# Layered 16-head cross-attention with hi/lo float32r splitting and a grouped layer

A Trainium2 kernel in raw Bass, and a series of changes to it. Each change is traced through the code, then its result is given.

The kernel runs three attention layers of 16 heads, with a grouped 16-head layer after the first, as one instruction stream per engine ordered only by semaphores. In each layer's `q_phase` PE projects queries in 32 items of 512 columns, Activation and the vector engine write the high and low parts to the six staging slots `sth` and `stl`, and `sp` stores them to `dQ` and reloads them per head into `QS` and `QX`. For each head PE forms score tiles, a row of negated maxima passes through `mrow` into `QS`, and Activation writes the exponentials into the four slots of `P`. The vector engine and GpSimd add the tiles into `acc` for the row sums, PE accumulates the values, and Activation copies them into `Oraw`. The vector engine multiplies `Oraw` by the reciprocals in `R` into `On`, which the `output` matmuls project and `add_output` adds to `xacc`.

## The inputs

The reference program's inputs, by name, type and shape:

~~~text
x: float32 [1, 2048, 256]
ctx_2048: float32 [1, 1601, 512]
mask_S_fk1: float32 [2048]
mask_S_fk0: float32 [2048]
L0_xattn_Wq: float32 [256, 1024]
L0_xattn_Wk: float32 [512, 1024]
L0_xattn_Wv: float32 [512, 1024]
L0_xattn_Wo: float32 [1024, 256]
L0_xattn_bo: float32 [256]
L0_xattn_token_indices_A: int32 [2]
L0_xattn_token_indices_B: int32 [2]
L1_xattn_wq: float32 [256, 256]
L1_xattn_wk: float32 [512, 64]
L1_xattn_wv: float32 [512, 64]
L1_xattn_wo: float32 [256, 256]
L1_xattn_norm_w: float32 [256]
L2_xattn_Wq: float32 [256, 1024]
L2_xattn_Wk: float32 [512, 1024]
L2_xattn_Wv: float32 [512, 1024]
L2_xattn_Wo: float32 [1024, 256]
L2_xattn_bo: float32 [256]
L2_xattn_token_indices_A: int32 [2]
L2_xattn_token_indices_B: int32 [2]
L3_xattn_Wq: float32 [256, 1024]
L3_xattn_Wk: float32 [512, 1024]
L3_xattn_Wv: float32 [512, 1024]
L3_xattn_Wo: float32 [1024, 256]
L3_xattn_bo: float32 [256]
L3_xattn_token_indices_A: int32 [2]
L3_xattn_token_indices_B: int32 [2]
~~~

## The kernel

This version passes the check below. Parts that the changes do not touch are left out, as marked.

~~~python
from contextlib import ExitStack
import numpy as np
import concourse.bass as bass
from concourse import mybir
from concourse.alu_op_type import AluOpType as ALU
F32 = mybir.dt.float32
F32R = mybir.dt.float32r
I32 = mybir.dt.int32
ACT = mybir.ActivationFunctionType
AX = mybir.AxisListType
P128 = 128
BIG, HEADS, D = 3, 16, 64
GROUPS, D1 = 4, 16
ROUNDS = HEADS // GROUPS
NQ, NK, C, CC = 2048, 1601, 256, 512
PAIRS = HEADS // 2
QT, KT = NQ // P128, -(-NK // P128)
KREST = NK - (KT - 1) * P128
KP = NK + 1
KCH = [(0, 402), (402, 400), (802, 400), (1202, 400)]
JQ = NQ // 512
CT, CCT = C // P128, CC // P128
SUNITS = QT * len(KCH)
SUPPRESS, SCALE, EPS = 20.0, 0.125, 1e-5
NROWS = 5
NONE = 4096
SCALE1 = D1 ** -0.5
QD = 32
MROW = 3 * QD + D1
NP = 4
HU = KT * JQ
QITEMS = PAIRS * JQ
SROWS = D + 4
MXROW = SROWS
DVE_T = (1, 2)
POOL_T = range(3, KT)
NSTG = 6
QUADS = BIG * PAIRS // 4
NW = BIG * PAIRS + 2
GUNITS = KT * JQ
GSTEPS = range(0, KT - 2)
def rows_of(t):
    return KREST if t == KT - 1 else P128
def words(ap):
    return ap.bitcast(F32)
def part(n, j, parts=4):
    return range(n * j // parts, n * (j + 1) // parts)
# ... lines 48 to 53 left out
def share(tiles, j):
    return [tiles[i] for i in part(len(tiles), j)]
def q_tiles(q):
    first = 10
    return part(SUNITS, q - first, QITEMS - first) if q >= first else range(0)
# ... lines 59 to 62 left out
def takes_row(h, t, j):
    return t == KT - 2 and j == 0 and h + 1 < HEADS
def takes_sums(h, t):
    return t == 2 and h > 0
# ... lines 67 to 92 left out
RING = ring_order()
RING_AT = {k: i for i, k in enumerate(RING)}
DVE_AT = {}
# ... lines 96 to 105 left out
BEFORE = before_order()
BEFORE_AT = {k: i for i, k in enumerate(BEFORE)}
def attention_layers(nc, a):
    with ExitStack() as ctx:
        base = 16512
        def at(name, shape, offset, dt=F32):
            return nc.alloc_sbuf_tensor_at(name, shape, dt, offset=offset)
        def sem(name):
            return ctx.enter_context(nc.semaphore(name))
        def dram(name, shape):
            return nc.dram_tensor(name, shape, F32, kind="Internal").ap()
# ... lines 117 to 136 left out
        QS = [at(f"QS{b}", [128, NQ], o + 8192 * b, F32R) for b in range(3)]
        o += 3 * 8192
        QX = [at(f"QX{b}", [128, NQ], o + 8192 * b, F32R) for b in range(2)]
        o += 2 * 8192
        KS = [at(f"KS{b}", [128, KP], o + 6432 * b, F32R) for b in range(3)]
# ... lines 142 to 144 left out
        KX = [at(f"KX{b}", [128, KP], o + 6432 * b, F32R) for b in range(2)]
# ... lines 146 to 148 left out
        P = at("P", [128, NP, JQ, 512], o)
        xh = at("xh", [128, CT, NQ], o, F32R)
        xl = at("xl", [128, CT, NQ], o + 16384, F32R)
        PG = [at(f"PG{i}", [128, 512], o + 2048 * i) for i in range(16)]
# ... lines 153 to 163 left out
        R = at("R", [128, 2, 512], o + 8192)
# ... lines 165 to 203 left out
        KG = [KX[0], KX[1], KS[0], KS[1]]
        GQ = [QX[0], QX[1]]
        Q4hi, Q4lo = QS[0], QS[1]
        Z = Zs[:, 0, :]
        GR = R[:, 0, :]
# ... lines 209 to 215 left out
        def bank(name):
            return ctx.enter_context(nc.psum_tensor(name, [128, 512], F32))
        ST = [bank(f"ST{i}") for i in range(3)]
        SS = [bank(f"SS{i}") for i in range(3)]
        OA, OB = bank("OA"), bank("OB")
        OAB = [OA, OB]
        PB = ST + SS + [OA, OB]
        GST = ST + [SS[2]]
        GS = [SS[0], SS[1], OB]
        GB = [SS[0], SS[1], OA, OB]
        GOB, GZB = OA, OB
# ... lines 227 to 244 left out
        d_wq, d_wo, d_m = sem("d_wq"), [sem(f"d_wo{b}") for b in range(2)], sem("d_m")
        d_s = [sem(f"d_s{b}") for b in range(3)]
        d_x = [sem(f"d_x{b}") for b in range(2)]
        d_v = [sem(f"d_v{b}") for b in range(2)]
        d_q = [sem(f"d_q{i}") for i in range(NSTG)]
        act_xh, dve_xl = sem("act_xh"), sem("dve_xl")
        pe_q, act_qh, dve_ql = sem("pe_q"), sem("act_qh"), sem("dve_ql")
        pe_s, pe_m, pe_o, pe_z = sem("pe_s"), sem("pe_m"), sem("pe_o"), sem("pe_z")
        dve_ss, act_z = sem("dve_ss"), sem("act_z")
        dve_m = sem("dve_m")
        pe_st, act_p, pe_pv = sem("pe_st"), sem("act_p"), sem("pe_pv")
        dve_a, pool_a = sem("dve_a"), sem("pool_a")
        act_o, dve_r, dve_on = sem("act_o"), sem("dve_r"), sem("dve_on")
        dve_bo = sem("dve_bo")
        pe_out, dve_out, d_out = sem("pe_out"), sem("dve_out"), sem("d_out")
        gd_k, gd_wq, gd_wo = sem("gd_k"), sem("gd_wq"), sem("gd_wo")
        act_sq, pe_sq, dve_var = sem("act_sq"), sem("pe_sq"), sem("dve_var")
        dve_inv, act_rms, g_xq = sem("dve_inv"), sem("act_rms"), sem("g_xq")
        pool_ones, dve_sel = sem("pool_ones"), sem("dve_sel")
        gpe_q, gact_q, gdve_q = sem("gpe_q"), sem("gact_q"), sem("gdve_q")
        gpe_o, gdve_x = sem("gpe_o"), sem("gdve_x")
        gd_q = sem("gd_q")
# ... lines 267 to 272 left out
        gpool_on = sem("gpool_on")
        def wait(eng, s, value):
            if value > 0:
                eng.wait_ge(s, value)
        def wait_bank(eng, at):
# ... lines 278 to 280 left out
            if kind == "x":
                eng.wait_ge(act_set, n + 1)
            elif kind == "c":
                eng.wait_ge(dve_cl, n + 1 if n < KT - 1 else KT + 1)
# ... lines 285 to 292 left out
        def wait_ring(eng, at):
            if at < len(SS):
                return
            kind, n, i = RING[at - len(SS)]
            if kind == "z":
                eng.wait_ge(act_z, 2 * n + i + 1)
            else:
                eng.wait_ge(dve_ss, DVE_AT[kind, n, i])
        def wait_added(eng, H, t):
            if t == 0:
                t = 1
            if t in DVE_T:
                eng.wait_ge(dve_a, 2 * len(DVE_T) * H + 2 * (DVE_T.index(t) + 1))
            else:
                eng.wait_ge(pool_a, 2 * len(POOL_T) * H + 2 * (POOL_T.index(t) + 1))
        def k_stored(m):
            return 32 + 64 * (m // 2) if m % 2 == 0 else 64 * (m // 2)
        def slot(H, t):
            return (KT * H + t) % NP
        block = ctx.enter_context(nc.Block())
        @block.sync
        def _(sp):
# ... lines 315 to 330 left out
            def load_wv(u):
                sp.dma_start(wv_raw[u % 2][:, :, :], a["wv"][u, :, :, :]).then_inc(d_wv[u % 2], 16)
            def load_wq_raw(n):
                sp.dma_start(wq_raw[n % 2][:, :, :], a["wq"][n, :, :, :]).then_inc(d_wqr[n % 2], 16)
# ... lines 335 to 354 left out
            def store_k(m):
                b, parts = m % 2, (skh, skl)
                for r in range(2):
# ... lines 358 to 361 left out
                    if m == 0:
                        sp.dma_start(dKG[r, :, :], words(parts[r][b][:, :])).then_inc(d_k[b], 16)
                    else:
                        for e in range(2):
# ... lines 366 to 374 left out
            for qd in range(QUADS):
                if qd < BIG:
                    sp.wait_ge(dve_ext, qd + 1)
                    sp.dma_start(dExt[qd, 0:4, :], words(ext[1:NROWS, :])).then_inc(d_ext, 16)
                    sp.dma_start(dExt[qd, 4:5, :], words(ext[0:1, :])).then_inc(d_ext, 16)
                sp.wait_ge(act_v, KT * (qd + 1))
                for w in range(4):
                    sp.dma_start(dV[4 * qd + w, :, :, :], sv[:, w, :, :]).then_inc(d_sv, 16)
                for i in range(4):
# ... lines 384 to 389 left out
                    sp.wait_ge(dve_wq, n + 1)
                    sp.dma_start(dWq[n // PAIRS, 0, :, n % PAIRS, :, :], words(wqs_h[n % 2][:, :, :])).then_inc(d_wqo[n % 2], 16)
                    sp.dma_start(dWq[n // PAIRS, 1, :, n % PAIRS, :, :], words(wqs_l[n % 2][:, :, :])).then_inc(d_wqo[n % 2], 16)
                    if n + 2 < BIG * PAIRS:
                        load_wq_raw(n + 2)
# ... lines 395 to 402 left out
            def load_head_k(H):
                b, n = H % 3, H // 2
                sp.dma_start(words(KS[b][0:D, :]), dK[n, H % 2, 0, :, :]).then_inc(d_s[b], 16)
                sp.dma_start(words(KS[b][D:D + NROWS, :]), dExt[H // HEADS, :, :]).then_inc(d_s[b], 16)
                sp.dma_start(words(QS[b][D:SROWS, :]), dBias.rearrange("m r q -> (m r) q")).then_inc(d_s[b], 16)
            def load_head_kx(H):
                sp.dma_start(words(KX[H % 2][:, :]), dK[H // 2, H % 2, :, :, :].rearrange("r d k -> (r d) k"))\
                    .then_inc(d_x[H % 2], 16)
            def wait_q(H):
                for i in range(JQ):
                    n = JQ * (H // 2) + i
                    sp.wait_ge(d_q[n % NSTG], 32 * (n // NSTG + 1))
            def load_head_q(H):
                sp.dma_start(words(QS[H % 3][0:D, :]), dQ[H // 2, H % 2, 1, :, :]).then_inc(d_s[H % 3], 16)
            def load_head_qx(H):
                sp.dma_start(words(QX[H % 2][:, :]), dQ[H // 2, H % 2, :, :, :].rearrange("r d q -> (r d) q"))\
                    .then_inc(d_x[H % 2], 16)
            def load_v(n):
                sp.dma_start(Vp[n % 2][:, :, :], dV[n, :, :, :]).then_inc(d_v[n % 2], 16)
            def load_wo(n):
                sp.dma_start(wo[n % 2][:, :], a["wo"][n, :, :]).then_inc(d_wo[n % 2], 16)
            def max_row(H):
                sp.wait_ge(dve_ss, DVE_AT["m", H, 0])
                sp.dma_start(words(QS[H % 3][MXROW:MXROW + 1, :]).rearrange("o (t p) -> o t p", p=128),
                             words(mrow[:, :])).then_inc(d_m, 16)
            def q_phase(l):
                H0, n0 = l * HEADS, l * PAIRS
                wait(sp, pe_z, 2 * H0)
                for r, to in ((0, wqh), (1, wql)):
                    sp.dma_start(words(to[:, :, :, :]), dWq[l, r, :, :, :, :]).then_inc(d_wq, 16)
                wait(sp, pe_st, HU * H0)
                for H in range(H0, H0 + 3):
                    load_head_k(H)
                for H in range(H0, H0 + 2):
                    load_head_kx(H)
                wait(sp, pe_pv, KT * H0)
                for n in range(n0, n0 + 2):
                    load_v(n)
                wait(sp, pe_o, 8 * n0)
                for n in range(n0, n0 + 2):
                    load_wo(n)
                for q in range(QITEMS):
                    n = QITEMS * l + q
                    p, j, i = n0 + q // JQ, slice(q % JQ * 512, q % JQ * 512 + 512), n % NSTG
                    sp.wait_ge(act_qh, n + 1)
                    sp.dma_start(dQ[p, :, 1, :, j], words(sth[i][:, :])).then_inc(d_q[i], 16)
                    sp.wait_ge(dve_ql, n + 1)
                    sp.dma_start(dQ[p, :, 0, :, j], words(stl[i][:, :])).then_inc(d_q[i], 16)
                    if q == 6:
                        wait_q(H0)
                        for H in range(H0, H0 + 2):
                            load_head_q(H)
                            load_head_qx(H)
                    if q == 12:
                        wait_q(H0 + 2)
                        load_head_q(H0 + 2)
                max_row(H0)
            def head(l, h):
                H = l * HEADS + h
                if h + 1 < HEADS:
                    max_row(H + 1)
                sp.wait_ge(pe_st, HU * (H + 1))
                if h + 3 < HEADS:
                    load_head_k(H + 3)
                    wait_q(H + 3)
                    load_head_q(H + 3)
                if h + 2 < HEADS:
                    load_head_kx(H + 2)
                    wait_q(H + 2)
                    load_head_qx(H + 2)
                if h % 2 == 1 and h + 4 < HEADS:
                    sp.wait_ge(pe_pv, KT * (H + 1))
                    load_v(H // 2 + 2)
                if h % 2 == 1 and h >= 3 and h + 2 < HEADS:
                    sp.wait_ge(pe_o, 8 * (H // 2))
                    load_wo(H // 2 + 1)
            def stack(to, hi, lo, order, done):
                for i, r in enumerate(order):
                    rows = QD if i < 3 else D1
                    src = (hi, lo)[r]
                    sp.dma_start(words(to[i * QD:i * QD + rows, :]), src[0:rows, :]).then_inc(done, 16)
            def group_q(h):
                g = h % GROUPS
# ... lines 486 to 491 left out
            def group_max(h):
                sp.wait_ge(gdve_mrow, h + 1)
                sp.dma_start(words(GQ[h % 2][MROW:MROW + 1, :]).rearrange("o (t p) -> o t p", p=128),
                             words(mrow[:, :])).then_inc(gd_m, 16)
            def group_layer():
                sp.wait_ge(pe_st, HU * HEADS)
                sp.dma_start(gwq[:, :, :], a["gwq"][0, :, :, :]).then_inc(gd_wq, 16)
                sp.dma_start(gwo[:, :], a["gwo"][0, :, :]).then_inc(gd_wo, 16)
                sp.wait_ge(pool_ones, GROUPS)
                for g in range(GROUPS):
                    k = slice(g * QD, g * QD + QD)
                    stack(KG[g], dKG[0, k, :], dKG[1, k, :], (0, 0, 1, 1), gd_k)
                for h in range(HEADS):
                    group_q(h)
                    if h % GROUPS == 0 and h + GROUPS < HEADS:
                        sp.dma_start(gwq[:, :, :], a["gwq"][h // GROUPS + 1, :, :, :]).then_inc(gd_wq, 16)
                    group_max(h)
                    if h % GROUPS == 1 and h > GROUPS:
                        sp.wait_ge(gpe_o, 8 * (h // GROUPS))
                        sp.dma_start(gwo[:, :], a["gwo"][h // GROUPS, :, :]).then_inc(gd_wo, 16)
                sp.wait_ge(gdve_x, 8 * ROUNDS)
# ... lines 513 to 518 left out
            for t in range(0, QT, 4):
                sp.wait_ge(dve_out, t + 4)
                sp.dma_start(a["out"][t * 128:(t + 4) * 128, :].rearrange("(t p) c -> p t c", p=128),
                             x_out[:, t:t + 4, :]).then_inc(d_out, 16)
            sp.wait_ge(d_out, 16 * QT // 4)
        @block.gpsimd
        def _(gp):
            gp.memset(ident[:, :], 0.0).then_inc(pool_set, 1)
            gp.wait_ge(pool_set, 1)
            gp.affine_select(out=ident[:, :], in_=ident[:, :], compare_op=ALU.not_equal, fill=1.0, base=0,
                             pattern=[[-1, 128]], channel_multiplier=1).then_inc(pool_set, 1)
            gp.memset(ones[:, :], 1.0).then_inc(pool_set, 1)
            gp.iota(row_no[:, 0:1], [[0, 1]], base=0, channel_multiplier=1).then_inc(pool_set, 1)
            gp.wait_ge(pool_set, 4)
            gp.wait_ge(d_bias, 32)
            gp.memset(sv[64:128, :, KT - 1, :], 0.0).then_inc(pool_sv, 1)
            gp.wait_ge(pool_sv, 1)
            gp.wait_ge(act_g, 4)
            gp.memset(Vg[:, :, :].rearrange("p t (g d) -> p (t g) d", g=GROUPS)[:, :, D1:QD], 1.0).then_inc(pool_vg, 1)
            def head(H):
                for t in POOL_T:
                    k = rows_of(t)
                    for c in range(2):
                        q = slice(2 * c, 2 * c + 2)
                        out = acc[H % 2][0:k, q, :]
                        gp.wait_ge(act_p, HU * H + JQ * t + 2 * c + 2)
                        if t == POOL_T[0]:
                            gp.wait_ge(dve_a, 2 * len(DVE_T) * (H + 1) - 1 + c)
                        else:
                            gp.wait_ge(pool_a, 2 * len(POOL_T) * H + 2 * (t - 1 - POOL_T[0]) + c + 1)
                        gp.tensor_tensor(out, out, P[0:k, slot(H, t), q, :], ALU.add).then_inc(pool_a, 1)
            def group_divide(h):
                g = h % GROUPS
                gp.wait_ge(gdve_r, h + 1)
                if g == 0 and h > 0:
                    gp.wait_ge(gpe_o, 8 * (h // GROUPS))
                for j in range(JQ):
                    q = slice(j * QD, j * QD + QD)
                    gp.tensor_tensor(On[g * QD:g * QD + QD, j * 512:(j + 1) * 512], Oraw[q, h % 2, :], GR[q, :],
                                     ALU.mult).then_inc(gpool_on, 1)
            def group_layer():
                gp.wait_ge(pe_st, HU * HEADS)
                for k in KG:
                    gp.memset(words(k[3 * QD:4 * QD, :]), 1.0).then_inc(pool_ones, 1)
                for h in range(HEADS):
                    group_divide(h)
            for l in range(BIG):
                for h in range(HEADS):
                    head(l * HEADS + h)
                if l == 0:
                    group_layer()
        @block.tensor
        def _(pe):
            pe.wait_ge(pool_set, 4)
            pe.wait_ge(d_xin, 32)
            for i in range(QT // 2):
                at = BEFORE_AT["x", i, 0]
                wait_bank(pe, at)
                for k in range(4):
# ... lines 578 to 632 left out
            def transpose_max(H):
                at = RING_AT["m", H, 0]
                pe.wait_ge(dve_m, H + 1)
                wait_ring(pe, at)
                pe.transpose(SS[at % 3][0:QT, 0:128], negm[:, :], ident[:, :]).then_inc(pe_m, 1)
            def scores(H, t, j):
                n, k = HU * H + JQ * t + j, rows_of(t)
                if t == 0 and j == 0:
                    pe.wait_ge(d_x[H % 2], 32 * (H // 2 + 1))
                    pe.wait_ge(d_m, 16 * (H + 1))
                wait(pe, act_p, n - 2)
                bank, q = ST[n % 3][0:k, :], slice(j * 512, (j + 1) * 512)
                pe.matmul(bank, KX[H % 2][:, t * 128:t * 128 + k], QX[H % 2][:, q], start=True, stop=False)
                pe.matmul(bank, KS[H % 3][0:MXROW + 1, t * 128:t * 128 + k], QS[H % 3][0:MXROW + 1, q],
                          start=False, stop=True).then_inc(pe_st, 1)
            def values(H, t):
                k, e, n = rows_of(t), H % 2, H // 2
                if t == 0:
                    pe.wait_ge(d_v[n % 2], 16 * (n // 2 + 1))
                    wait(pe, act_o, 2 * H)
                pe.wait_ge(act_p, HU * H + JQ * t + JQ)
                for j in range(JQ):
# ... lines 655 to 658 left out
            def sums(H):
                pe.wait_ge(pool_a, 2 * len(POOL_T) * (H + 1))
                for c in range(2):
                    at = RING_AT["z", H, c]
                    wait_ring(pe, at)
                    for e in range(2):
                        last = pe.matmul(SS[at % 3][64 * e:64 * e + 64, :], ones[:, 0:64], acc[H % 2][:, 2 * c + e, :],
                                         start=True, stop=True)
                    last.then_inc(pe_z, 1)
            def output(n, i):
                at, ct, j = RING_AT["o", n, i], i % CT, i // CT
                if i == 0:
                    pe.wait_ge(d_wo[n % 2], 16 * (n // 2 + 1))
                if ct == 0:
                    pe.wait_ge(dve_on, 4 * (2 * n + 1) + j + 1)
                wait_ring(pe, at)
                pe.matmul(SS[at % 3][:, :], wo[n % 2][:, ct * 128:(ct + 1) * 128], On[:, j * 512:(j + 1) * 512],
                          start=True, stop=True).then_inc(pe_o, 1)
            def q_phase(l):
                H0 = l * HEADS
                wait(pe, act_p, HU * H0)
                pe.wait_ge(d_wq, 32 * (l + 1))
                for q in range(QITEMS):
                    n, p, j = QITEMS * l + q, q // JQ, slice(q % JQ * 512, q % JQ * 512 + 512)
                    if p == 0:
                        pe.wait_ge(dve_xl, JQ * l + q + 1)
                    if q >= 3:
                        pe.wait_ge(dve_ql, n - 2)
                    bank = ST[q % 3][:, :]
                    for ct in range(CT):
                        pe.matmul(bank, wqh[:, p, ct, :], xh[:, ct, j], start=ct == 0, stop=False)
                        pe.matmul(bank, wqh[:, p, ct, :], xl[:, ct, j], start=False, stop=False)
                        last = pe.matmul(bank, wql[:, p, ct, :], xh[:, ct, j], start=False, stop=ct == CT - 1)
                    last.then_inc(pe_q, 1)
                    for i in q_tiles(q):
                        s_tile(H0, i)
                transpose_max(H0)
                pe.wait_ge(dve_ql, QITEMS * (l + 1))
                for j in range(JQ):
                    scores(H0, 0, j)
            def head(l, h):
                H = l * HEADS + h
                for t in range(KT):
                    ahead, tiles = s_tiles(h, t)
                    for j in range(JQ):
                        if t + 1 < KT:
                            scores(H, t + 1, j)
                        elif h + 1 < HEADS:
                            scores(H + 1, 0, j)
                        if takes_row(h, t, j):
                            transpose_max(H + 1)
                        if o_item(h, t, j) is not None:
                            output(l * PAIRS + (h - 3) // 2, o_item(h, t, j))
                        for i in share(tiles, j):
                            s_tile(H + ahead, i)
                    values(H, t)
                    if takes_sums(h, t):
                        sums(H - 1)
            def end(l):
                sums(l * HEADS + HEADS - 1)
                for i in range(8):
                    output(l * PAIRS + PAIRS - 1, i)
# ... lines 721 to 727 left out
            def group_s(h, i):
                if i == 0:
                    pe.wait_ge(gd_q, 64 * (h + 1))
                    wait(pe, gdve_mrow, h)
                if i >= len(GS):
                    pe.wait_ge(gdve_s, h * SUNITS + i - len(GS) + 1)
# ... lines 734 to 792 left out
            def all_p(h):
                pe.wait_ge(gact_p, (h + 1) * GUNITS)
            def group_layer():
                pe.wait_ge(dve_ss, DVE_AT["o", PAIRS - 1, 7])
                for j in range(JQ):
                    pe.wait_ge(act_sq, j + 1)
                    for ct in range(CT):
                        last = pe.matmul(GB[j][:, :], ones[:, :], PG[2 * (j % 2) + ct][:, :],
                                         start=ct == 0, stop=ct == CT - 1)
                    last.then_inc(pe_sq, 1)
                pe.wait_ge(g_xq, 1)
                group_project(0)
                pe.wait_ge(pool_vg, 1)
                pe.wait_ge(gd_k, 16 * 4 * GROUPS)
                pe.wait_ge(dve_sel, 4)
                for i in range(SUNITS):
                    group_s(0, i)
                group_transpose_max(0)
                for h in range(HEADS):
                    if h % GROUPS == 3 and h + 1 < HEADS:
                        all_p(h - 1)
                        rnd = h // GROUPS + 1
                        group_project(rnd)
                        group_attend(h, lambda j: pe.wait_ge(gdve_q, 4 * rnd + j + 1))
                    else:
                        group_attend(h)
                    if h % GROUPS == 0 and h > 0:
                        all_p(h)
                        group_output(h // GROUPS - 1)
                all_p(HEADS - 1)
                group_output(ROUNDS - 1)
# ... lines 824 to 839 left out
        def _(act):
            def copy(out, in_):
                return act.activation(out, in_, ACT.Copy)
# ... lines 843 to 851 left out
            def split_wk(m):
                act.wait_ge(d_wk[m % 2], 16 * (m // 2 + 1))
                wait(act, pe_k, 4 * (m - 1))
                copy(wkh[m % 2][:, :, :], wk_raw[m % 2][:, :, :]).then_inc(act_wk, 1)
# ... lines 856 to 859 left out
            def split_wq(n):
                act.wait_ge(d_wqr[n % 2], 16 * (n // 2 + 1))
                wait(act, d_wqo[n % 2], 32 * (n // 2))
                copy(wqs_h[n % 2][:, :, :], wq_raw[n % 2][:, :, :]).then_inc(act_wq, 1)
            def take_k(m):
                for c, (o, w) in enumerate(KCH):
# ... lines 866 to 869 left out
                    else:
                        if c == 0 and m >= 2:
                            wait(act, d_k[m % 2], k_stored(m - 2))
                        copy(skh[m % 2][:, o:o + w], bank[:, 0:w]).then_inc(act_k, 1)
            for m in range(2):
# ... lines 875 to 888 left out
            for qd in range(QUADS):
                wait(act, d_sv, 64 * qd)
                for t in range(KT):
                    k = rows_of(t)
# ... lines 893 to 904 left out
            def exps(H, t):
                at = KT * H + t
                if at % (KT * HEADS) >= NP:
                    act.wait_ge(pe_pv, at - NP + 1)
                    wait_added(act, (at - NP) // KT, (at - NP) % KT)
                else:
                    act.wait_ge(pe_q, QITEMS * (H // HEADS + 1))
                for j in range(JQ):
                    n, k = HU * H + JQ * t + j, rows_of(t)
                    act.wait_ge(pe_st, n + 1)
                    act.activation(P[0:k, slot(H, t), j, :], ST[n % 3][0:k, :], ACT.Exp, scale=SCALE).then_inc(act_p, 1)
            def take_o(H):
                act.wait_ge(pe_pv, KT * (H + 1))
                for c in range(2):
                    if H % HEADS > 0:
                        act.wait_ge(dve_on, 4 * H - 2 + 2 * c)
                    copy(Oraw[:, c, :], OAB[c][:, :]).then_inc(act_o, 1)
            def take_z(H):
                for c in range(2):
                    act.wait_ge(pe_z, 2 * H + c + 1)
                    copy(Zs[:, c, :], SS[RING_AT["z", H, c] % 3][:, :]).then_inc(act_z, 1)
            def q_phase(l):
                H0 = l * HEADS
                wait(act, pe_pv, KT * H0)
                wait(act, pool_a, 2 * len(POOL_T) * H0)
                for j in range(JQ):
                    if l == 1:
                        act.wait_ge(gdve_x, 8 * (ROUNDS - 1) + 2 * j + 2)
                    elif l > 1:
                        act.wait_ge(dve_ss, DVE_AT["o", l * PAIRS - 1, 2 * j + 1])
                    q = slice(j * 512, j * 512 + 512)
                    copy(xh[:, :, q], xacc[:, :, q]).then_inc(act_xh, 1)
                for q in range(QITEMS):
                    n = QITEMS * l + q
                    act.wait_ge(pe_q, n + 1)
                    wait(act, d_q[n % NSTG], 32 * (n // NSTG))
                    copy(sth[n % NSTG][:, :], ST[q % 3][:, :]).then_inc(act_qh, 1)
                exps(H0, 0)
            def head(l, h):
                H = l * HEADS + h
                for t in range(KT):
                    if takes_sums(h, t - 1):
                        take_z(H - 1)
                    if t + 1 < KT:
                        exps(H, t + 1)
                    elif h + 1 < HEADS:
                        exps(H + 1, 0)
                take_o(H)
# ... lines 953 to 958 left out
            def group_take_z(h):
                act.wait_ge(gpe_z, h + 1)
                wait(act, gdve_r, h)
                copy(Z, GZB[:, :]).then_inc(gact_z, 1)
            def group_attend(h):
                for t in range(KT):
                    k = rows_of(t)
                    for j in range(JQ):
                        u = JQ * t + j
                        act.wait_ge(gpe_st, h * GUNITS + u + 1)
                        if u >= len(PG) or h > 0:
                            v = max(u - len(PG), -1) + 1
                            act.wait_ge(gpe_pv, h * KT + -(-v // JQ))
                        act.activation(PG[u % len(PG)][0:k, :], GST[j][0:k, :], ACT.Exp, scale=SCALE1).then_inc(gact_p, 1)
                act.wait_ge(gpe_pv, (h + 1) * KT)
                if h > 1:
                    act.wait_ge(gpool_on, 4 * (h - 1))
                elif h == 1:
                    act.wait_ge(gpe_z, 1)
                copy(Oraw[:, h % 2, :], GOB[:, :]).then_inc(gact_o, 1)
                group_take_z(h)
            def group_layer():
                act.wait_ge(dve_ss, DVE_AT["o", PAIRS - 1, 7])
                for j in range(JQ):
                    if j >= 2:
                        act.wait_ge(pe_sq, j - 1)
                    for ct in range(CT):
                        last = act.activation(PG[2 * (j % 2) + ct][:, :], xacc[:, ct, j * 512:(j + 1) * 512], ACT.Square)
                    last.then_inc(act_sq, 1)
                act.wait_ge(pe_sq, JQ)
                act.wait_ge(dve_inv, JQ)
                act.activation(On[:, :], On[:, :], ACT.Sqrt).then_inc(act_rms, 1)
                group_hi(0)
                for h in range(HEADS):
                    if h % GROUPS == 3 and h + 1 < HEADS:
                        group_hi(h // GROUPS + 1)
                    group_attend(h)
# ... lines 996 to 1003 left out
        def _(dve):
            dve.wait_ge(d_msk, 16)
            dve.tensor_scalar(msk[:, :], msk[:, :], -1.0, 1.0, ALU.mult, ALU.add).then_inc(dve_bias, 1)
            dve.wait_ge(dve_bias, 1)
            dve.tensor_scalar(msk[:, :], msk[:, :], -SUPPRESS / SCALE, None, ALU.mult).then_inc(dve_bias, 1)
            dve.wait_ge(dve_bias, 2)
            dve.tensor_copy(bias_h[:, :], msk[:, :]).then_inc(dve_bias, 1)
            dve.wait_ge(dve_bias, 3)
            dve.tensor_tensor(bias_l[:, :], msk[:, :], bias_h[:, :], ALU.subtract).then_inc(dve_bias, 1)
            for t in range(KT):
                bank, k = PB[BEFORE_AT["c", t, 0] % 8][:, :].rearrange("p (c k) -> p c k", c=CCT), rows_of(t)
                dve.wait_ge(act_set, QT // 2 + t + 1 + (t == KT - 1))
                q = slice(t * 128, t * 128 + k)
                dve.tensor_tensor(cl[:, :, q], bank[:, :, 0:k], ch[:, :, q], ALU.subtract).then_inc(dve_cl, 1)
            dve.tensor_tensor(cl[:, :, NK:KP], bank[:, :, KREST - 1:KREST], ch[:, :, NK:KP], ALU.subtract)\
                .then_inc(dve_cl, 1)
            def split_wk(m):
                dve.wait_ge(act_wk, m + 1)
                dve.tensor_tensor(wkl[m % 2][:, :, :], wk_raw[m % 2][:, :, :], wkh[m % 2][:, :, :], ALU.subtract)\
                    .then_inc(dve_wk, 1)
            def split_wv(u):
                dve.wait_ge(act_wv, u + 1)
                dve.tensor_tensor(wvl[:, :, u % 4, :], wv_raw[u % 2][:, :, :], wvh[:, :, u % 4, :], ALU.subtract)\
                    .then_inc(dve_wv, 1)
# ... lines 1028 to 1037 left out
            def key_rows(l):
                if l == 0:
# ... lines 1040 to 1044 left out
                    dve.wait_ge(dve_tok, 1)
                    dve.tensor_scalar(tok_add[:, :, :], tok[:, :, :], 0.0, float(NK), ALU.is_lt, ALU.mult).then_inc(dve_tok, 1)
                    dve.wait_ge(dve_tok, 2)
                    dve.tensor_tensor(tok[:, :, :], tok[:, :, :], tok_add[:, :, :], ALU.add).then_inc(dve_tok, 1)
# ... lines 1049 to 1054 left out
                dve.wait_ge(dve_tok, n + 2)
                dve.tensor_scalar(hit[:, :], hit[:, :], -1.0, 1.0, ALU.mult, ALU.add).then_inc(dve_tok, 1)
                dve.wait_ge(dve_tok, n + 3)
                dve.tensor_scalar(hit2[:, :], key[:, :], tok[:, l, 0:1], None, ALU.is_equal).then_inc(dve_tok, 1)
# ... lines 1059 to 1061 left out
                dve.wait_ge(dve_tok, n + 5)
                dve.tensor_tensor(hit2[:, :], hit2[:, :], hit[:, :], ALU.mult).then_inc(dve_tok, 1)
                dve.wait_ge(dve_tok, n + 6)
                wait(dve, d_ext, 32 * l)
                dve.tensor_scalar(ext[:, :], hit2[:, :], first_row[:, 0:1], None, ALU.add).then_inc(dve_ext, 1)
            for m in range(2):
# ... lines 1068 to 1085 left out
            def s_max(H, i):
                dve.wait_ge(pe_s, SUNITS * H + i + 1)
                w, c = KCH[i % len(KCH)][1], i % len(KCH)
                dve.tensor_reduce(mpart[H % 2][:, i // len(KCH), c:c + 1], SS[RING_AT["s", H, i] % 3][:, 0:w],
                                  AX.X, ALU.max).then_inc(dve_ss, 1)
            def head_max(H):
                dve.wait_ge(dve_ss, DVE_AT["s", H, SUNITS - 1])
                wait(dve, pe_m, H)
                dve.tensor_reduce(negm[:, :], mpart[H % 2][:, :, :], AX.X, ALU.max, negate=True).then_inc(dve_m, 1)
            def max_row(H):
                dve.wait_ge(pe_m, H + 1)
                wait(dve, d_m, 16 * H)
                dve.tensor_copy(mrow[:, :], SS[RING_AT["m", H, 0] % 3][0:QT, 0:128]).then_inc(dve_ss, 1)
            def add(H, t):
                for c in range(2):
                    q = slice(2 * c, 2 * c + 2)
                    out = acc[H % 2][:, q, :]
                    dve.wait_ge(act_p, HU * H + JQ * t + 2 * c + 2)
                    if t == 1:
                        wait(dve, pe_z, 2 * (H - 1))
                        dve.tensor_tensor(out, P[:, slot(H, 0), q, :], P[:, slot(H, 1), q, :], ALU.add).then_inc(dve_a, 1)
                    else:
                        dve.wait_ge(dve_a, 4 * H + c + 1)
                        dve.tensor_tensor(out, out, P[:, slot(H, t), q, :], ALU.add).then_inc(dve_a, 1)
            def reciprocals(H, piece):
                c, q = piece // 4, slice(piece % 4 * 128, piece % 4 * 128 + 128)
                dve.wait_ge(act_z, 2 * H + c + 1)
                dve.reciprocal(R[:, c, q], Zs[:, c, q]).then_inc(dve_r, 1)
            def divide(H, j):
                c, r, e = j // 2, slice(64 * (j % 2), 64 * (j % 2) + 64), H % 2
                dve.wait_ge(dve_r, 8 * H + 4 * c + 4)
                dve.wait_ge(act_o, 2 * H + c + 1)
                wait(dve, pe_o, 8 * (H // 2))
                dve.tensor_tensor(On[64 * e:64 * e + 64, j * 512:(j + 1) * 512], Oraw[r, c, :], R[r, c, :], ALU.mult)\
                    .then_inc(dve_on, 1)
            def add_output(n, i):
                dve.wait_ge(pe_o, 8 * n + i + 1)
                x = xacc[:, i % CT, i // CT * 512:i // CT * 512 + 512]
                dve.tensor_tensor(x, SS[RING_AT["o", n, i] % 3][:, :], x, ALU.add).then_inc(dve_ss, 1)
            def add_bias(l, i):
                x = xacc[:, i % CT, i // CT * 1024:i // CT * 1024 + 1024]
                dve.tensor_scalar(x, x, bo[:, l, i % CT:i % CT + 1], None, ALU.add).then_inc(dve_bo, 1)
            def q_phase(l):
                H0 = l * HEADS
                for j in range(JQ):
                    q = slice(j * 512, j * 512 + 512)
                    dve.wait_ge(act_xh, JQ * l + j + 1)
                    dve.tensor_tensor(xl[:, :, q], xacc[:, :, q], xh[:, :, q], ALU.subtract).then_inc(dve_xl, 1)
                for q in range(QITEMS):
                    n = QITEMS * l + q
                    dve.wait_ge(act_qh, n + 1)
                    dve.tensor_tensor(stl[n % NSTG][:, :], ST[q % 3][:, :], sth[n % NSTG][:, :], ALU.subtract)\
                        .then_inc(dve_ql, 1)
                    for i in q_tiles(q):
                        s_max(H0, i)
                head_max(H0)
                max_row(H0)
            def head(l, h):
                H = l * HEADS + h
                for t in range(KT):
                    ahead, tiles = s_tiles(h, t)
                    for j in range(JQ):
                        if takes_row(h, t, j):
                            max_row(H + 1)
                        if o_item(h, t, j) is not None:
                            add_output(l * PAIRS + (h - 3) // 2, o_item(h, t, j))
                        for i in share(tiles, j):
                            s_max(H + ahead, i)
                    if t == KT - 3 and h + 1 < HEADS:
                        head_max(H + 1)
                    if t in DVE_T:
                        add(H, t)
                    if h == 0 and 3 <= t < 7:
                        add_bias(l, t - 3)
                    if h > 0 and 3 <= t < 11:
                        reciprocals(H - 1, t - 3)
                    if h > 0 and t in (7, 8, 11, 12):
                        divide(H - 1, (7, 8, 11, 12).index(t))
            def end(l):
                H, n = l * HEADS + HEADS - 1, l * PAIRS + PAIRS - 1
                for c in range(2):
                    for piece in range(4 * c, 4 * c + 4):
                        reciprocals(H, piece)
                    for j in (2 * c, 2 * c + 1):
                        divide(H, j)
                for i in range(8):
                    add_output(n, i)
            def group_lo(rnd):
                for j in range(JQ):
                    q = slice(j * 512, (j + 1) * 512)
                    dve.wait_ge(gact_q, 4 * rnd + j + 1)
                    dve.tensor_tensor(Q4lo[:, q], GST[j][:, :], Q4hi[:, q], ALU.subtract).then_inc(gdve_q, 1)
            def group_s_max(h, i):
                w = KCH[i % len(KCH)][1]
                if i == 0:
                    wait(dve, gdve_m, h)
                dve.wait_ge(gpe_s, h * SUNITS + i + 1)
                dve.tensor_reduce(mpart[0][:, i // len(KCH), i % len(KCH):i % len(KCH) + 1], GS[i % len(GS)][:, 0:w],
                                  AX.X, ALU.max).then_inc(gdve_s, 1)
            def group_max(h):
                dve.wait_ge(gdve_s, (h + 1) * SUNITS)
                dve.tensor_reduce(negm[:, :], mpart[0][:, :, :], AX.X, ALU.max, negate=True).then_inc(gdve_m, 1)
                dve.wait_ge(gpe_m, h + 1)
                wait(dve, gd_m, 16 * h)
                dve.tensor_copy(mrow[:, :], SS[0][0:QT, 0:128]).then_inc(gdve_mrow, 1)
            def group_reciprocals(h):
                dve.wait_ge(gact_z, h + 1)
                wait(dve, gpool_on, 4 * h)
                dve.reciprocal(GR[:, :], Z[:, :]).then_inc(gdve_r, 1)
            def group_attend(h):
# ... lines 1196 to 1207 left out
            def group_layer():
                for j in range(GROUPS):
                    dve.tensor_scalar(sel[:, j * QD:(j + 1) * QD], ones[:, 0:QD], ident[:, j * QD + D1:j * QD + D1 + 1],
                                      None, ALU.mult).then_inc(dve_sel, 1)
                for j in range(JQ):
                    dve.wait_ge(pe_sq, j + 1)
                    dve.tensor_scalar(rawQ[:, j * 512:(j + 1) * 512], GB[j][:, :], 1.0 / C, EPS, ALU.mult, ALU.add)\
                        .then_inc(dve_var, 1)
                for j in range(JQ):
                    q = slice(j * 512, (j + 1) * 512)
                    dve.wait_ge(dve_var, j + 1)
                    dve.reciprocal(On[:, q], rawQ[:, q]).then_inc(dve_inv, 1)
                dve.wait_ge(act_rms, 1)
                dve.wait_ge(d_small, 64)
                for ct in range(CT):
                    last = dve.scalar_tensor_tensor(xq[:, ct, :], xacc[:, ct, :], nw[:, ct:ct + 1], On[:, :],
                                                    ALU.mult, ALU.mult)
                last.then_inc(g_xq, 1)
                group_lo(0)
                for i in range(SUNITS):
                    group_s_max(0, i)
                group_max(0)
                for h in range(HEADS):
                    if h % GROUPS == 3 and h + 1 < HEADS:
                        group_lo(h // GROUPS + 1)
                    group_attend(h)
                    if h % GROUPS == 0 and h > 0:
                        group_add(h // GROUPS - 1)
                group_add(ROUNDS - 1)
# ... lines 1237 to 1246 left out
def kernel(**inp):
# ... lines 1248 to 1257 left out
    for l, k in enumerate(big):
# ... lines 1259 to 1263 left out
        A, B = np.asarray(inp[k + "token_indices_A"]), np.asarray(inp[k + "token_indices_B"])
# ... lines 1265 to 1278 left out
    def vectors(v):
        return np.ascontiguousarray(v.reshape(BIG, CT, P128).transpose(0, 2, 1))
    wo = wo.reshape(BIG * PAIRS, 2 * D, C)
    arrays = {
# ... lines 1283 to 1292 left out
        "key": np.tile(np.minimum(np.arange(KP), NK - 1).astype(f), (NROWS, 1)),
    }
    nc = bacc.Bacc("TRN2", target_bir_lowering=False, num_devices=1)
    aps = {k: nc.dram_tensor(f"in_{k}", v.shape, mybir.dt.from_np(v.dtype), kind="ExternalInput").ap()
           for k, v in arrays.items()}
    aps["out"] = nc.dram_tensor("out", (NQ, C), F32, kind="ExternalOutput").ap()
# ... lines 1299 to 1302 left out
~~~

## The check

Each version is built for the chip and then run in the instruction-level simulator with its race detector on. The run must end, and the outputs must be finite and agree with the reference within bounds. A version can fail by a data race (a PSUM bank conflict among them), a semaphore race, a deadlock, NaN or inf, wrong values, a read of memory that it has not written, or a refusal by the build. The simulator fills memory that was never written with NaN and refuses most reads of bytes that still belong to an earlier tile.

## Change 1, to the kernel above

~~~diff
--- before.py
+++ after.py
@@ -411,7 +411,7 @@
             def wait_q(H):
                 for i in range(JQ):
                     n = JQ * (H // 2) + i
-                    sp.wait_ge(d_q[n % NSTG], 32 * (n // NSTG + 1))
+                    sp.wait_ge(d_q[n % NSTG], 64 * (n // NSTG + 1))
             def load_head_q(H):
                 sp.dma_start(words(QS[H % 3][0:D, :]), dQ[H // 2, H % 2, 1, :, :]).then_inc(d_s[H % 3], 16)
             def load_head_qx(H):
@@ -445,9 +445,11 @@
                     n = QITEMS * l + q
                     p, j, i = n0 + q // JQ, slice(q % JQ * 512, q % JQ * 512 + 512), n % NSTG
                     sp.wait_ge(act_qh, n + 1)
-                    sp.dma_start(dQ[p, :, 1, :, j], words(sth[i][:, :])).then_inc(d_q[i], 16)
+                    for e in range(2):
+                        sp.dma_start(dQ[p, e, 1, :, j], words(sth[i][e * D:e * D + D, :])).then_inc(d_q[i], 16)
                     sp.wait_ge(dve_ql, n + 1)
-                    sp.dma_start(dQ[p, :, 0, :, j], words(stl[i][:, :])).then_inc(d_q[i], 16)
+                    for e in range(2):
+                        sp.dma_start(dQ[p, e, 0, :, j], words(stl[i][e * D:e * D + D, :])).then_inc(d_q[i], 16)
                     if q == 6:
                         wait_q(H0)
                         for H in range(H0, H0 + 2):
@@ -937,7 +939,7 @@
                 for q in range(QITEMS):
                     n = QITEMS * l + q
                     act.wait_ge(pe_q, n + 1)
-                    wait(act, d_q[n % NSTG], 32 * (n // NSTG))
+                    wait(act, d_q[n % NSTG], 64 * (n // NSTG))
                     copy(sth[n % NSTG][:, :], ST[q % 3][:, :]).then_inc(act_qh, 1)
                 exps(H0, 0)
             def head(l, h):
~~~

Each staged query store is split into two DMAs of 64 partitions, one per head of the pair, and both `wait_q` and the wait in Activation's `q_phase` count 64 per item on `d_q`. Two things are to be checked: whether each half of `sth` and `stl` lands in the `dQ` rows of its head, and whether every wait on `d_q` matches the four stores made per item.

The store that is replaced wrote `dQ[p, :, 1, :, j]`, head first, from partitions 0 to 127 of `sth[i]`. With `D = 64`, `e = 0` now sends partitions 0-63 to `dQ[p, 0, 1, :, j]` and `e = 1` sends 64-127 to `dQ[p, 1, 1, :, j]`. The `stl` pair does the same for plane 0. Every byte goes to the row it had, which is where `load_head_q` and `load_head_qx` index by `H % 2`.

Each item now raises its `d_q` slot four times by 16, which is 64. `wait_q` asks for `64 * (n // NSTG + 1)`, all stores of item `n` and of the slot's earlier items. At `q == 6` it needs items 0-3 and at `q == 12` items 4-7, all issued by then.

Activation's `64 * (n // NSTG)` at `n = 6` is item 0's full 64, and the vector engine writes `stl` only behind `act_qh`. Item 6's stores follow `act_qh` at 7, so they cannot fill in for item 0's. Both waits count whole items.

Verdict: it passes the check.

Result: the version passed the check.

## Change 2, on top of change 1

~~~diff
--- before.py
+++ after.py
@@ -939,7 +939,7 @@
                 for q in range(QITEMS):
                     n = QITEMS * l + q
                     act.wait_ge(pe_q, n + 1)
-                    wait(act, d_q[n % NSTG], 64 * (n // NSTG))
+                    wait(act, d_q[n % NSTG], 32 * (n // NSTG))
                     copy(sth[n % NSTG][:, :], ST[q % 3][:, :]).then_inc(act_qh, 1)
                 exps(H0, 0)
             def head(l, h):
~~~

Activation's wait on `d_q` before refilling `sth` drops from 64 to 32 per earlier use of the slot, while each item is still stored by four DMAs. Two things are to be checked: whether all earlier reads of `sth` are complete when Activation overwrites it, and whether all earlier reads of `stl` are complete when the vector engine overwrites it behind `act_qh`.

In the version it starts from, an item raises its slot by 64: two stores of `sth[i]`, then two of `stl[i]`, 16 each. At `n = 6` Activation now asks `d_q[0]` for 32. Each store covers 64 partitions and runs on sixteen DMA engines that post +1 each. The Trainium skill's page "DMA: Bandwidth & Descriptors" states that completion is not FIFO per issuing engine and that an intermediate count does not tell which bytes have landed. Eight engines through all four stores give 32 while the other eight have finished none. The wait then passes with parts of `sth[0]` still unread, and `copy(sth[n % NSTG][:, :], ...)` overwrites them.

For `stl[0]`, the vector engine's only order behind the stores is `dve.wait_ge(act_qh, n + 1)`, which inherits Activation's 32. Even when that 32 is exactly the two `sth` stores, neither `stl` store need have finished reading.

So the awaited 32 can be met by either pair of stores or by a mixture, and both staging buffers can be overwritten while item 0 is being stored.

Verdict: it fails with a semaphore race.

Result: the version failed with a semaphore race.

~~~text
SemaphoreRace: Activation (I-32018) waits for semaphore $153 d_q0 >= 32, which can be met by SP (I-584) (incremented it to 16), SP (I-585) (incremented it to 32) and also by SP (I-587) (incremented it to 48), SP (I-588) (incremented it to 64): on hardware the wait may pass after either.
~~~

## Change 3, to the kernel above

This one passes the check and is taken as given; a later change starts from it.

~~~diff
--- before.py
+++ after.py
@@ -251,7 +251,7 @@
         pe_q, act_qh, dve_ql = sem("pe_q"), sem("act_qh"), sem("dve_ql")
         pe_s, pe_m, pe_o, pe_z = sem("pe_s"), sem("pe_m"), sem("pe_o"), sem("pe_z")
         dve_ss, act_z = sem("dve_ss"), sem("act_z")
-        dve_m = sem("dve_m")
+        dve_m, dve_mrow = sem("dve_m"), sem("dve_mrow")
         pe_st, act_p, pe_pv = sem("pe_st"), sem("act_p"), sem("pe_pv")
         dve_a, pool_a = sem("dve_a"), sem("pool_a")
         act_o, dve_r, dve_on = sem("act_o"), sem("dve_r"), sem("dve_on")
@@ -1096,6 +1096,7 @@
                 dve.wait_ge(pe_m, H + 1)
                 wait(dve, d_m, 16 * H)
                 dve.tensor_copy(mrow[:, :], SS[RING_AT["m", H, 0] % 3][0:QT, 0:128]).then_inc(dve_ss, 1)
+                dve.sem_inc(dve_mrow, 1)
             def add(H, t):
                 for c in range(2):
                     q = slice(2 * c, 2 * c + 2)
~~~

## Change 4, on top of change 1

~~~diff
--- before.py
+++ after.py
@@ -254,7 +254,7 @@
         dve_m = sem("dve_m")
         pe_st, act_p, pe_pv = sem("pe_st"), sem("act_p"), sem("pe_pv")
         dve_a, pool_a = sem("dve_a"), sem("pool_a")
-        act_o, dve_r, dve_on = sem("act_o"), sem("dve_r"), sem("dve_on")
+        act_o, dve_r, pool_on = sem("act_o"), sem("dve_r"), sem("pool_on")
         dve_bo = sem("dve_bo")
         pe_out, dve_out, d_out = sem("pe_out"), sem("dve_out"), sem("d_out")
         gd_k, gd_wq, gd_wo = sem("gd_k"), sem("gd_wq"), sem("gd_wo")
@@ -537,9 +537,21 @@
             gp.wait_ge(pool_sv, 1)
             gp.wait_ge(act_g, 4)
             gp.memset(Vg[:, :, :].rearrange("p t (g d) -> p (t g) d", g=GROUPS)[:, :, D1:QD], 1.0).then_inc(pool_vg, 1)
+            def divide(H, j):
+                c, r, e = j // 2, slice(64 * (j % 2), 64 * (j % 2) + 64), H % 2
+                gp.wait_ge(dve_r, 8 * H + 4 * c + 4)
+                gp.wait_ge(act_o, 2 * H + c + 1)
+                wait(gp, pe_o, 8 * (H // 2))
+                wait(gp, pool_on, 4 * H + j)
+                gp.tensor_tensor(On[64 * e:64 * e + 64, j * 512:(j + 1) * 512], Oraw[r, c, :], R[r, c, :], ALU.mult)\
+                    .then_inc(pool_on, 1)
             def head(H):
                 for t in POOL_T:
                     k = rows_of(t)
+                    if H % HEADS > 0 and t in (8, 9, 11, 12):
+                        gp.wait_ge(pool_a, 2 * len(POOL_T) * H + 2 * (t - POOL_T[0]))
+                        divide(H - 1, (8, 9, 11, 12).index(t))
+                        gp.wait_ge(pool_on, 4 * H - 3 + (8, 9, 11, 12).index(t))
                     for c in range(2):
                         q = slice(2 * c, 2 * c + 2)
                         out = acc[H % 2][0:k, q, :]
@@ -560,6 +572,7 @@
                                      ALU.mult).then_inc(gpool_on, 1)
             def group_layer():
                 gp.wait_ge(pe_st, HU * HEADS)
+                gp.wait_ge(pool_on, 4 * HEADS)
                 for k in KG:
                     gp.memset(words(k[3 * QD:4 * QD, :]), 1.0).then_inc(pool_ones, 1)
                 for h in range(HEADS):
@@ -567,6 +580,9 @@
             for l in range(BIG):
                 for h in range(HEADS):
                     head(l * HEADS + h)
+                gp.wait_ge(pool_a, 2 * len(POOL_T) * HEADS * (l + 1))
+                for j in range(JQ):
+                    divide(l * HEADS + HEADS - 1, j)
                 if l == 0:
                     group_layer()
         @block.tensor
@@ -672,7 +688,7 @@
                 if i == 0:
                     pe.wait_ge(d_wo[n % 2], 16 * (n // 2 + 1))
                 if ct == 0:
-                    pe.wait_ge(dve_on, 4 * (2 * n + 1) + j + 1)
+                    pe.wait_ge(pool_on, 4 * (2 * n + 1) + j + 1)
                 wait_ring(pe, at)
                 pe.matmul(SS[at % 3][:, :], wo[n % 2][:, ct * 128:(ct + 1) * 128], On[:, j * 512:(j + 1) * 512],
                           start=True, stop=True).then_inc(pe_o, 1)
@@ -919,7 +935,7 @@
                 act.wait_ge(pe_pv, KT * (H + 1))
                 for c in range(2):
                     if H % HEADS > 0:
-                        act.wait_ge(dve_on, 4 * H - 2 + 2 * c)
+                        act.wait_ge(pool_on, 4 * H - 2 + 2 * c)
                     copy(Oraw[:, c, :], OAB[c][:, :]).then_inc(act_o, 1)
             def take_z(H):
                 for c in range(2):
@@ -1112,14 +1128,9 @@
             def reciprocals(H, piece):
                 c, q = piece // 4, slice(piece % 4 * 128, piece % 4 * 128 + 128)
                 dve.wait_ge(act_z, 2 * H + c + 1)
+                if piece == 0:
+                    wait(dve, pool_on, 4 * H)
                 dve.reciprocal(R[:, c, q], Zs[:, c, q]).then_inc(dve_r, 1)
-            def divide(H, j):
-                c, r, e = j // 2, slice(64 * (j % 2), 64 * (j % 2) + 64), H % 2
-                dve.wait_ge(dve_r, 8 * H + 4 * c + 4)
-                dve.wait_ge(act_o, 2 * H + c + 1)
-                wait(dve, pe_o, 8 * (H // 2))
-                dve.tensor_tensor(On[64 * e:64 * e + 64, j * 512:(j + 1) * 512], Oraw[r, c, :], R[r, c, :], ALU.mult)\
-                    .then_inc(dve_on, 1)
             def add_output(n, i):
                 dve.wait_ge(pe_o, 8 * n + i + 1)
                 x = xacc[:, i % CT, i // CT * 512:i // CT * 512 + 512]
@@ -1161,15 +1172,11 @@
                         add_bias(l, t - 3)
                     if h > 0 and 3 <= t < 11:
                         reciprocals(H - 1, t - 3)
-                    if h > 0 and t in (7, 8, 11, 12):
-                        divide(H - 1, (7, 8, 11, 12).index(t))
             def end(l):
                 H, n = l * HEADS + HEADS - 1, l * PAIRS + PAIRS - 1
                 for c in range(2):
                     for piece in range(4 * c, 4 * c + 4):
                         reciprocals(H, piece)
-                    for j in (2 * c, 2 * c + 1):
-                        divide(H, j)
                 for i in range(8):
                     add_output(n, i)
             def group_lo(rnd):
~~~

The `divide` of the big layers moves from the vector engine to GpSimd, with `pool_on` replacing `dve_on` and new waits around it. Two things are to be checked: whether the waits of GpSimd's `head` and `divide` form no cycle with those of the other engines, and whether `R`, `Oraw` and `On` are each overwritten only after their last readers have finished.

With `NP = 4`, `exps(H, t)` waits for the add of tile `t - 4`. Inside a head GpSimd divides only before its adds at 8, 9, 11 and 12, so its adds through 7 let Activation reach tile 11 and PE reach `t = 10`, where the vector engine issues piece 7 of `reciprocals(H - 1, t - 3)`. Piece 0 needs `pool_on` at `4 * (H - 1)`, raised by the end of GpSimd's `head(H - 1)`; `take_o(H - 1)` needs no later divides. `output` in head `h` uses heads up to `h - 2`, divided by GpSimd's head `h - 1`. The `pe_o` wait was already met at `t = 7` in the version it starts from. No wait points forward.

`R`: piece 0 waits for all divides of earlier heads, and the other pieces queue behind it. `Oraw[:, c, :]`: `4 * H - 2 + 2 * c` includes divides 2c and 2c + 1 of `H - 1`. `On`: `pe_o` at `8 * (H // 2)` means every earlier pair's matmuls are done. After layers 0 and 1 Activation waits for the last `add_output`, which lies behind `output` and the layer's 64th divide. GpSimd's added waits on `pool_a` and `pool_on` keep its adds, divides and memsets apart, and `act_p` does so where layer 2 begins.

Verdict: it passes the check.

Result: the version passed the check.

## Change 5, to the kernel above

~~~diff
--- before.py
+++ after.py
@@ -411,7 +411,7 @@
             def wait_q(H):
                 for i in range(JQ):
                     n = JQ * (H // 2) + i
-                    sp.wait_ge(d_q[n % NSTG], 32 * (n // NSTG + 1))
+                    sp.wait_ge(d_q[n % NSTG], 64 * (n // NSTG + 1))
             def load_head_q(H):
                 sp.dma_start(words(QS[H % 3][0:D, :]), dQ[H // 2, H % 2, 1, :, :]).then_inc(d_s[H % 3], 16)
             def load_head_qx(H):
~~~

`wait_q` asks for 64 per item on `d_q` instead of 32, with the stores and Activation's wait unchanged. Two things are to be checked: whether the stores `sp` has issued ahead of each `wait_q` call can bring every awaited `d_q` to its value, and whether the `dQ` blocks read by `load_head_q` and `load_head_qx` have landed by then.

An item is stored by two DMAs of 16, so it adds 32 to its slot of `d_q`. The first call is `wait_q(H0)` at `q == 6`, placed after the stores of item 6. For `i = 0` it asks `d_q[0]` for 64; items 0 and 6 share slot 0 and both are issued, so 64 arrives. For `i = 1` it asks `d_q[1]` for 64. Only item 1 has been issued into slot 1, which makes 32. The next store into slot 1 is item 7, one pass later in the same loop of `sp`, behind this very wait.

The landing of the `dQ` blocks is not in doubt: 32 already counts both stores of item 1, and 64 would count more than the reader needs.

The circle lies inside one engine. `sp` waits for `d_q[1]` at 64, the missing 32 are `sp`'s own next stores, and no other engine stores into that slot. Activation can pass its wait of 32 and raise `act_qh` to 8, but `sp` never takes it up. `load_head_q(H0)` and `load_head_qx(H0)` are never issued, so head 0 has no queries.

Verdict: it deadlocks.

Result: the version deadlocked.

~~~text
DeadlockException: Deadlock detected!
simulate(): machine quiescent with 52 timeline(s) still parked — deadlock:
  core 0 I-1994: parked on SemWait { wait: SyncWait { sync_type: semaphore, id: 172, ant_name: Some("act_p"), wait_mode: sem_ge_imm, wait_value: Some(14), wait_reg: None }, receive_overhead_ns: 8 }
  core 0 I-31840: parked on SemWait { wait: SyncWait { sync_type: semaphore, id: 161, ant_name: Some("pe_q"), wait_mode: sem_ge_imm, wait_value: Some(12), wait_reg: None }, receive_overhead_ns: 4 }
  core 0 I-41858: parked on SemWait { wait: SyncWait { sync_type: semaphore, id: 164, ant_name: Some("pe_s"), wait_mode: sem_ge_imm, wait_value: Some(1), wait_reg: None }, receive_overhead_ns: 7 }
[cut]
~~~

## Change 6, on top of change 4

~~~diff
--- before.py
+++ after.py
@@ -572,7 +572,6 @@
                                      ALU.mult).then_inc(gpool_on, 1)
             def group_layer():
                 gp.wait_ge(pe_st, HU * HEADS)
-                gp.wait_ge(pool_on, 4 * HEADS)
                 for k in KG:
                     gp.memset(words(k[3 * QD:4 * QD, :]), 1.0).then_inc(pool_ones, 1)
                 for h in range(HEADS):
~~~

GpSimd's `group_layer` no longer waits for `pool_on` to reach `4 * HEADS` before its memsets of `KG`. Two things are to be checked: whether the wait on `pe_st` alone frees the `KG` rows being set, and whether the last `divide` calls are finished with `On`, `Oraw` and `R` before the group layer overwrites them on any engine.

`pe_st` at `HU * HEADS`, 52 * 16 = 832, means that every score matmul of layer 0 has finished, and those are the printed readers of `KX` and `KS` in layer 0. Rows 96-127 of the four `KG` tiles are free. For `On`, `Oraw` and `R`, PE's and Activation's group layers first wait for `DVE_AT["o", PAIRS - 1, 7]`, which lies behind `output` and its `pool_on` of 64. Both places hold.

What is left is GpSimd's own order. The last `divide(15, 3)` waits for `pool_on` at 63 and raises it to 64, and no GpSimd wait asks for 64 before the memsets. `pe_st` was met before the divides began. The Trainium skill's page "GPSIMD Engine Reference" states that consecutive Pool instructions are no barrier between Q7 cores.

`divide` reads and writes operands that start at different partitions, so a core's 16 partitions count from the operand's first. The divide writes `On[64:128]` and gives 96-111 to its third core; the memset starts at 96 and gives them to its first. Two cores may write that group at once, an unsafe overlap although the bytes differ.

Verdict: it fails with a data race.

Result: the version failed with a data race.

~~~text
RaceCondition: Serialization hazard (Pool instruction with Q7 core 2 writing SBUF partitions 96-111 then Pool instruction with Q7 core 0 writing SBUF partitions 96-111): the earlier instruction is Pool instruction #395 and engine Pool is only synchronized with Pool instructions through #394 when the current instruction issues; two Q7 cores both reading, or both writing, the same 16 SBUF partitions at the same time can corrupt data and hang the Pool engine (seen on trn2 hardware). Make the Pool engine wait for the earlier instruction's completion before it issues the current one.
Earlier instruction:
[cut]
~~~

## Change 7, on top of change 3

~~~diff
--- before.py
+++ after.py
@@ -422,7 +422,7 @@
             def load_wo(n):
                 sp.dma_start(wo[n % 2][:, :], a["wo"][n, :, :]).then_inc(d_wo[n % 2], 16)
             def max_row(H):
-                sp.wait_ge(dve_ss, DVE_AT["m", H, 0])
+                sp.wait_ge(dve_mrow, H + 1)
                 sp.dma_start(words(QS[H % 3][MXROW:MXROW + 1, :]).rearrange("o (t p) -> o t p", p=128),
                              words(mrow[:, :])).then_inc(d_m, 16)
             def q_phase(l):
~~~

The sync engine's `max_row` waits for `dve_mrow` to reach `H + 1` instead of waiting on `dve_ss` before it copies `mrow` into `QS`. Two things are to be checked: whether the count `H + 1` belongs to head `H` in every layer, and whether the vector engine's write of `mrow` is complete when `dve.sem_inc` raises `dve_mrow`.

The vector engine calls `max_row` once in `q_phase(l)` for `H0` and once in `head(l, h)` for `H + 1` where `takes_row` is true, at t = 11, j = 0, for h = 0 to 14. That is 16 calls per layer, in head order, with `H` running on from 0 to 47. Each call raises `dve_mrow` by one, so `H + 1` belongs to head `H` in all three layers. The group layer counts on `gdve_mrow`. The first place holds.

The copy into `mrow` carries `.then_inc(dve_ss, 1)`; `dve.sem_inc(dve_mrow, 1)` is a second instruction, with no wait between the two. The Trainium skill's page "PSUM — Partial Sum Buffer" states that a sequencer instruction waits only until earlier instructions are dispatched, so a trailing increment is no completion signal.

For head 0, `dve_mrow` can therefore be 1 while `dve.tensor_copy(mrow[:, :], ...)` is still writing. `sp` passes its wait and its DMA reads `mrow` into row 68 of `QS[0]`. Its earlier wait on `dve_ql` concerns instructions ahead of the copy, so nothing orders this read behind the write.

Verdict: it fails with a data race.

Result: the version failed with a data race.

~~~text
RaceCondition: Single-core race (core 0)
READ(mrow_55) without proper synchronization with prior op WRITE(mrow_55) which is DVE instruction #319, but this READ is only synchronized with DVE instructions through #318. The current op is SDMA packets on HWDGE queue of SP (qSPDynamicHW) engines 0,1,2,3,4,5,6,7,8,9,10,11,12,13,14,15 (#353 on engine 0).
Prior Instruction I-42030 : DVE TensorCopy wait:S[pe_m]>=1 out=[dt.float32r@mrow_55_set:[[128, 16], [1, 128]]] in=[dt.float32@SS1_set:[[512, 16], [1, 128]]]  update:S[dve_ss]++1
Current Instruction I-725 :  SP DMACopy wait:S[dve_mrow]>=1 out=[dt.float32@QS0_65_set+139264:[[2048, 1], [128, 16], [1, 128]]] in=[dt.float32@mrow_55_set:[[128, 16], [1, 1], [1, 128]]] queue=qSPDynamicHW mode=Copy oob_is_err=True cce_op=AluOpType.bypass single_packet=False ant_dge_precooked=False  update:S[d_m]+=16
~~~

## Change 8, to the kernel above

~~~diff
--- before.py
+++ after.py
@@ -1159,15 +1159,11 @@
                         add_bias(l, t - 3)
                     if h > 0 and 3 <= t < 11:
                         reciprocals(H - 1, t - 3)
-                    if h > 0 and t in (7, 8, 11, 12):
-                        divide(H - 1, (7, 8, 11, 12).index(t))
             def end(l):
                 H, n = l * HEADS + HEADS - 1, l * PAIRS + PAIRS - 1
                 for c in range(2):
                     for piece in range(4 * c, 4 * c + 4):
                         reciprocals(H, piece)
-                    for j in (2 * c, 2 * c + 1):
-                        divide(H, j)
                 for i in range(8):
                     add_output(n, i)
             def group_lo(rnd):
~~~

Both calls of `divide` are removed from the vector engine's `head` and `end`, while its definition and the waits on `dve_on` stay. Two things are to be checked: whether `dve_on` reaches the values awaited in `output` and `take_o`, and whether `On` holds the divided head outputs when the matmuls of `output` read it.

The only printed increment of `dve_on` is in `divide`, one per call, and the diff removes both places that call it. `dve_on` stays 0. Activation's `take_o(H)` skips its wait for `H = 0`, but for `H = 1` and `c = 0` it asks for `4 * H - 2 + 2 * c`, which is 2. `output(0, 0)` would ask for `4 * (2 * n + 1) + j + 1`, which is 5. Neither is reachable, and `take_o(1)` comes first, at the end of head 1, while pair 0 is projected only from head 3 on.

`On` is a second fault: `divide` is its writer in the first layer, so it would hold no head output. The matmuls of `output` are never issued, so this is not met.

The stall then spreads. Activation has issued `exps(2, 0)`, so `act_p` stands at 2 * 52 + 4 = 108. GpSimd's first add of head 2 needs 2 * 52 + 12 + 2 = 118. PE's `scores(2, 1, 3)` has n = 111 and needs `act_p` at 109. Every later step waits on these, and no remaining instruction raises `dve_on`.

Verdict: it deadlocks.

Result: the version deadlocked.

~~~text
DeadlockException: Deadlock detected!
simulate(): machine quiescent with 22 timeline(s) still parked — deadlock:
  core 0 I-2114: parked on SemWait { wait: SyncWait { sync_type: semaphore, id: 172, ant_name: Some("act_p"), wait_mode: sem_ge_imm, wait_value: Some(118), wait_reg: None }, receive_overhead_ns: 8 }
  core 0 I-32177: parked on SemWait { wait: SyncWait { sync_type: semaphore, id: 178, ant_name: Some("dve_on"), wait_mode: sem_ge_imm, wait_value: Some(2), wait_reg: None }, receive_overhead_ns: 8 }
  core 0 I-32179: parked on DeviceAcquire { device: Engine { engine: Activation, component: WAIT_STAGE }, role: OTHER, parts: DeviceParts { mask: 65535, mode: 0 } }
  core 0 I-32182: parked on DeviceAcquire { device: Engine { engine: Activation, component: WAIT_STAGE }, role: OTHER, parts: DeviceParts { mask: 65535, mode: 0 } }
[cut]
~~~
